# A change to a kernel

A Trainium2 kernel in raw Bass. Each change is traced through the code before it is run; then its result is given, and at the end why.

## The inputs

From the reference program:

~~~python
kernel_name = 'mk_metaformer_d4_conv_nchw128_r4_93643e'
~~~

The reference program's inputs, by name, type and shape:

~~~text
x: float32 [8, 32, 16, 16]
L0_conv_Wq: float32 [32, 32]
L0_conv_bq: float32 [32]
L0_conv_Wk: float32 [32, 32]
L0_conv_bk: float32 [32]
L0_conv_Wv: float32 [32, 32]
L0_conv_bv: float32 [32]
L0_ffn_router_w: float32 [32, 8]
L0_ffn_router_b: float32 [8]
L0_ffn_expert_w: float32 [8, 32, 32]
L0_ffn_expert_b: float32 [8, 32]
L1_conv_W: float32 [32, 32, 3, 3]
L1_ffn_gate_w: float32 [16, 32]
L1_ffn_gate_b: float32 [16]
L1_ffn_weight1: float32 [16, 33, 128]
L1_ffn_weight2: float32 [16, 129, 32]
L2_conv_Wv: float32 [32, 32]
L2_conv_bv: float32 [32]
L2_conv_Wom: float32 [32, 108]
L2_conv_bom: float32 [108]
L2_conv_Wo: float32 [32, 32]
L2_conv_gamma: float32 [32]
L2_conv_beta: float32 [32]
L2_conv_Wc: float32 [32, 32]
L2_ffn_router_w: float32 [32, 8]
L2_ffn_router_b: float32 [8]
L2_ffn_expert_w: float32 [8, 32, 32]
L2_ffn_expert_b: float32 [8, 32]
L3_conv_Wk: float32 [32, 32]
L3_conv_bk: float32 [32]
L3_conv_Wq: float32 [32, 32]
L3_conv_bq: float32 [32]
L3_conv_Wv: float32 [32, 32]
L3_conv_bv: float32 [32]
L3_conv_Wu: float32 [32, 32]
L3_conv_bu: float32 [32]
L3_conv_pos_enc: float32 [4, 3969]
L3_ffn_gate_w: float32 [16, 32]
L3_ffn_gate_b: float32 [16]
L3_ffn_weight1: float32 [16, 33, 128]
L3_ffn_weight2: float32 [16, 129, 32]
~~~

## The kernel

This version passes the check below. Parts that the changes do not touch are left out, as marked.

~~~python
import concourse.bass as bass
from concourse import mybir
from contextlib import ExitStack
B, C, HH, WW = 8, 32, 16, 16
NPIX = HH * WW
P = 128
B4 = P // C
NBH = B // B4
NT = B * NPIX // P
F = NT * C
E8 = 8
E16, HID = 16, 128
HEADS, HC = 4, 8
# ... lines 14 to 34 left out
TURNED = 8
NEAR = 12 * WW
TURNED_BY_ACT = 2
NORM_BANKS = ((0, 7), (0, 3), (0, 1), (0, 5), (5, 3), (0, 5), (0, 1), (0, 5))
FAR = 2.0 ** 100
FILL_BN = (6, 6)
# ... lines 41 to 48 stand in the diff
LINE = B * PADW
XRN = PADW * LINE
SLOT = B * NPIX
ON_ACT1 = (4, 4, 4, 4, 4, 4, 3, 3)
IN_PAIRS = (2, 1, 1, 1, 1, 1, 1, 1)
# ... lines 54 to 56 left out
def distance_jobs():
    act, one, two = [], [], []
    for g in range(8):
# ... lines 60 to 64 left out
        one += [(g, (tap,)) for tap in on_dve[paired:]]
    n, m = len(one) + len(two), len(two)
    dve = [(two if 0 < k < n - 1 and k * m // (n - 2) > (k - 1) * m // (n - 2) else one).pop(0) for k in range(n)]
# ... lines 68 to 78 left out
    at, out = 0, {}
# ... lines 80 to 84 left out
CST_SPEC = [("ident", 128), ("one", 1), ("eps6", 1), ("eps5", 1), ("zero", 1),
# ... lines 86 to 103 left out
def metaformer(nc, x_in, cst_in, wa_in, wb_in, wc_in, wd_in, out):
    fp32 = mybir.dt.float32
    ALU, ACT, AX = mybir.AluOpType, mybir.ActivationFunctionType, mybir.AxisListType
    with ExitStack() as ctx:
# ... lines 108 to 112 left out
        def view(t, col, dims, p0=0, n=P):
            if isinstance(t, tuple):
                t, first = t
                col = first + col
            if isinstance(t, Bank):
                t, col = psum, t.at + col
            w = t.shape[1]
            return bass.AP(t, p0 * w + col, [[w, n]] + [list(d) for d in dims])
        sem = lambda name: ctx.enter_context(nc.semaphore(name))
        XT, XN, XNC, YC = sb("XT", F), sb("XN", F), sb("XNC", F), sb("YC", F)
        SQ = sb("SQ", F)
        XC = sb("XC", F)
        cst, wa, wb, wc, wd = sb("cst", NCST), sb("wa", NWA), sb("wb", max(NWB, 2 * PRN)), sb("wc", NWC), sb("wd", NWD)
        s16, mean, var, sd, rstd = (sb(n, NT) for n in ("s16", "mean", "var", "sd", "rstd"))
        QC, VT = sb("QC", HEADS * F), sb("VT", F)
        VZ = sb("VZ", F)
        mx, nm, rs, den, e0 = (sb(n, 64) for n in ("mx", "nm", "rs", "den", "e0"))
        bqh = sb("bqh", HEADS)
        spare = sb("spare", 32)
        LG, EX, KEY, S1, S2, GW = (sb(n, NT * E8) for n in ("LG", "EX", "KEY", "S1", "S2", "GW"))
        Y2 = sb("Y2", F)
        RINGS = sb("RINGS", 18 * F)
        PTS, SM, YG = (RINGS, 0), (RINGS, TURNED * 512), (RINGS, 2 * TURNED * 512)
# ... lines 136 to 163 left out
        psum = ctx.enter_context(nc.psum_tensor("bank", [P, 8 * 512], fp32))
# ... lines 165 to 171 left out
        bank = [Bank(i) for i in range(8)]
# ... lines 173 to 181 left out
        ident = cv("ident", 128)
# ... lines 183 to 186 left out
        x_turned, xt_kept, bu_added = sem("x_turned"), sem("xt_kept"), sem("bu_added")
        centred, sq_made = sem("centred"), sem("sq_made")
        var_ready, sd_ready, xn_ready, xn_turned, xnc_ready = (
            sem(n) for n in ("var_ready", "sd_ready", "xn_ready", "xn_turned", "xnc_ready"))
        q_done, k_done, v_done, qc_ready, k0_ready, vt_ready, bqh_ready = (
            sem(n) for n in ("q_done", "k_done", "v_done", "qc_ready", "k0_ready", "vt_ready", "bqh_ready"))
        scored, nm_ready, p_ready, pt_done, pts_ready, pts_by_act, av_done = (
            sem(n) for n in ("scored", "nm_ready", "p_ready", "pt_done", "pts_ready", "pts_by_act", "av_done"))
        vz_clear, vz_ready = sem("vz_clear"), sem("vz_ready")
        yg_ready, yg_turned = sem("yg_ready"), sem("yg_turned")
# ... lines 197 to 206 left out
        pa_set, h_turned, ht_ready = sem("pa_set"), sem("h_turned"), sem("ht_ready")
# ... lines 208 to 218 left out
        om_done, om_used, val_done, val_used, lxa_ready, xw_ready, lxa_clear = (
            sem(n) for n in ("om_done", "om_used", "val_done", "val_used", "lxa_ready", "xw_ready", "lxa_clear"))
# ... lines 221 to 225 left out
        paired, wo_done = sem("paired"), sem("wo_done")
        smp_ready, smp_turned, sc_ready, mean_done, mean_ready, sum_ready, sum_done, cen_ready, sq_ready, sq_done, bn_ready, dc_ready = (
            sem(n) for n in ("smp_ready", "smp_turned", "sc_ready", "mean_done", "mean_ready", "sum_ready", "sum_done", "cen_ready",
                             "sq_ready", "sq_done", "bn_ready", "dc_ready"))
# ... lines 230 to 235 stand in the diff
            return tap // 3 * LINE + m * PADW + tap % 3
        def every(slot, tap):
            return view(slot, 0, [[WW, HH * B], [1, WW]]), view(XR, xr_at(tap), [[PADW, HH * B], [1, WW]])
        def every_other(slot, tap, bh):
# ... lines 240 to 269 left out
        def _(pool):
# ... lines 271 to 274 left out
            pool.memset(VZ[:, :], 0.0).then_inc(vz_clear, 1)
# ... lines 276 to 278 left out
            pool.memset(LXA[:, :], 0.0).then_inc(lxa_clear, 1)
# ... lines 280 to 288 left out
            def masked(turn, b):
                pool.wait_ge(hy_ready, B * turn + b + 1)
                for half in range(2):
                    hy = by_trio(HY, (2 * b + half) * HYN)
                    ins = pool.tensor_tensor(hy, hy, by_point(MM, 2 * b + half), ALU.mult)
                ins.then_inc(hym_ready, 1)
            def pairs(turn, b, half):
# ... lines 296 to 298 left out
                pool.tensor_tensor(second, second, first, ALU.add).then_inc(paired, 1)
            def last(turn, b, half):
                i = B * turn + b
                pool.wait_ge(prod_used, IMQ * i + 5 + half)
                pool.wait_ge(paired, 4 * i + 1 + half)
# ... lines 304 to 309 stand in the diff
                pool.tensor_tensor(sd[:, :], EX[:, 0:NT], mean[:, :], ALU.mult).then_inc(shares_ready, 1)
                pool.tensor_tensor(by_e, by_e, view(mean, 0, [[1, NT], [0, E8]]), ALU.mult).then_inc(shares_ready, 1)
                for s in range(ON_POOL):
# ... lines 313 to 318 stand in the diff
            for turn in range(2):
                rows_off(turn, 0)
                rows_off(turn, 1)
                masked(turn, 0)
                rows_off(turn, 2)
# ... lines 324 to 335 left out
            ones_row(1)
        @block.scalar
        def _(act):
            tables = [0]
            def table(func):
# ... lines 341 to 347 stand in the diff
                                   ACT.Square).then_inc(sq_made, 1)
                for bh in range(NBH):
                    act.wait_ge(var_ready, NBH * n + bh + 1)
                    act.activation(sd[:, 8 * bh:8 * bh + 8], var[:, 8 * bh:8 * bh + 8], ACT.Sqrt, scale=1.0 / C,
                                   bias=cv(eps, 1)).then_inc(sd_ready, 1)
                if NORM_SRC[n] is not None:
                    for bh in range(NBH):
                        bk, at = NORM_SRC[n][bh]
                        ins = act.activation(XT[:, bh * NPIX:(bh + 1) * NPIX], bk[:, at:at + NPIX], ACT.Copy)
                    ins.then_inc(xt_kept, 1)
            def norm(n, eps, then=None):
                deviations(n, eps)
                for bh in range(NBH):
                    act.wait_ge(xn_turned, turned(n, bh))
                    act.activation(XNC[:, bh * NPIX:(bh + 1) * NPIX], bank[NORM_BANKS[n][bh]][:, 0:NPIX],
                                   ACT.Copy).then_inc(xnc_ready, 1)
                if then is not None:
                    table(then)
            def queries0(bh):
                act.wait_ge(q_done, bh + 1)
                act.activation(QC[:, bh * NPIX:(bh + 1) * NPIX], (bank[1], bank[6])[bh][:, 0:NPIX], ACT.Identity,
                               bias=wa[:, WA["bq0"]:WA["bq0"] + 1]).then_inc(qc_ready, 1)
            def attend():
                for s in range(B):
# ... lines 372 to 383 stand in the diff
                    act.wait_ge(nm_ready, s + 1)
                    for j in range(2):
                        u, at = 2 * s + j, s * 512 + j * NEAR
                        ins = act.activation(view(SM, at, [[1, NEAR]]), view(SM, at, [[1, NEAR]]), ACT.Exp, scale=-1.0,
                                             bias=nm[:, u:u + 1], accum_out=rs[:, u:u + 1])
                    ins.then_inc(p_ready, 1)
                for bh in range(NBH):
# ... lines 391 to 396 stand in the diff
                def keep(s):
                    act.wait_ge(expert_done, turn * 8 + s + 1)
                    act.activation(view(EXB, s * 512, [[1, 512]]), bank[2 + s][:, :], ACT.Copy).then_inc(expert_kept, 1)
                keep(0)
                act.wait_ge(second_ready, turn + 1)
                act.activation(EX[:, 0:NT], var[:, :], ACT.Exp).then_inc(ex_ready, 1)
                act.wait_ge(ex_ready, 2 * turn + 1)
                act.activation(EX[:, NT:2 * NT], EX[:, 0:NT], ACT.Identity, bias=cv("one", 1)).then_inc(ex_ready, 1)
# ... lines 405 to 407 left out
                act.activation(GT[:, 0:P], bank[1][:, 0:P], ACT.Copy).then_inc(gwt_ready, 1)
            def expert_choice(turn):
# ... lines 410 to 412 left out
                table(ACT.Gelu)
                act.wait_ge(g_turned, turn + 1)
                act.activation(GT[:, :], bank[2][:, 0:NPIX], ACT.Copy).then_inc(gt_ready, 1)
                act.wait_ge(pooled, turn + 1)
                act.wait_ge(pa_set, 2 * turn + 1)
                act.activation(view(PA, 0, [[1, B], [C, E16]], n=C), view(bank[3], 0, [[E16, B], [1, E16]], n=C),
                               ACT.Copy).then_inc(pa_ready, 1)
# ... lines 420 to 422 left out
                act.activation(view(HT, 0, [[1, F]]), bank[0][:, :], ACT.Copy).then_inc(ht_ready, 1)
            act.dma_start(cst[:, 0:HEAD], cst_in[:, 0:HEAD]).then_inc(head_s, 16)
            act.wait_ge(head_s, 16)
            norm(0, "eps6", then=ACT.Exp)
# ... lines 427 to 430 left out
            norm(1, "eps5", then=ACT.Exp)
# ... lines 432 to 439 left out
            for bh in range(NBH):
                act.wait_ge(xn_turned, NBH * 2 + 2 * bh + 1)
                spread_out(lambda o, i: act.activation(o, i, ACT.Copy), bh, 0).then_inc(xr_act, 1)
# ... lines 443 to 453 left out
            table(ACT.Sqrt)
            act.wait_ge(d2_ready, 1)
            act.activation(D2[:, :], D2[:, :], ACT.Sqrt).then_inc(l2_ready, 1)
            norm(3, "eps5", then=ACT.Exp)
            expert_choice(0)
            norm(4, "eps6")
            def points_out(i):
                act.wait_ge(t_done, i + 1)
                after(act, sel_done, 9 * (i - 1))
                act.activation(view(LXT, i % 2 * NPIX, [[1, NPIX]], n=LXW), bank[7][0:LXW, 0:NPIX],
                               ACT.Copy).then_inc(lxt_ready, 1)
# ... lines 465 to 471 left out
            def rows_hat(i):
# ... lines 473 to 480 left out
                act.activation(hy, hy, ACT.Relu, scale=-1.0, bias=cv("one", 1)).then_inc(hy_ready, 1)
            def hats(i, t):
# ... lines 483 to 489 left out
                act.activation(view(HX, hx, [[1, 3 * NPIX]]), view(HX, hx, [[1, 3 * NPIX]]), ACT.Relu, scale=-1.0,
                               bias=cv("one", 1)).then_inc(hat_ready, 1)
            def deform(turn, src, src_ready, counts):
                after(act, val_done, VALUE_PIECES * turn)
                for bh in range(NBH):
                    act.wait_ge(src_ready, counts[bh])
                    act.activation(view(XW, bh * NR * NA * WW, [[NA * WW, NR], [WW, NA], [1, WW]]),
                                   view(src, bh * NPIX, [[WW, NR], [7 * WW, NA], [1, WW]]), ACT.Copy).then_inc(xw_ready, 1)
                act.wait_ge(lxa_ready, pointed(turn, 0))
                act.activation(view(MM, 0, [[KG, 2], [1, KG]]), view(bank[4], 2 * KG, [[3 * KG, 2], [1, KG]]),
                               ACT.Copy).then_inc(mm_ready, 1)
                for b in range(B):
                    i = B * turn + b
                    if b == 0:
                        points_out(i)
                        act.wait_ge(lxa_ready, pointed(turn, 1))
                        act.activation(view(MM, 2 * KG, [[KG, 2], [2 * KG, B4 - 1], [1, KG]]),
                                       view(bank[0], 2 * KG, [[512, 2], [3 * KG, B4 - 1], [1, KG]]), ACT.Copy).then_inc(mm_ready, 1)
# ... lines 508 to 518 left out
                for bh in range(NBH):
                    act.wait_ge(smp_turned, NBH * turn + bh + 1)
                    act.activation(YC[:, bh * NPIX:(bh + 1) * NPIX], bank[7 - bh][:, 0:NPIX], ACT.Copy).then_inc(sc_ready, 1)
# ... lines 522 to 526 left out
                table(ACT.Sqrt)
                act.wait_ge(sq_done, turn + 1)
                act.activation(c2[:, 1:2], bank[2][:, 0:1], ACT.Sqrt, bias=cv("eps5", 1)).then_inc(bsd_ready, 1)
# ... lines 530 to 537 left out
            norm(5, "eps5", then=ACT.Exp)
            top2(1)
            norm(6, "eps6", then=ACT.Exp)
# ... lines 541 to 554 left out
            def weights(gr):
# ... lines 556 to 558 left out
                act.activation(view(PTS, s % TURNED * 512, [[1, 512]]), turned3_bank[s % 3][:, :], ACT.Copy).then_inc(pts3_act, 1)
            for gr in range(GROUPS3):
                for i in range(4):
# ... lines 562 to 566 left out
                    if gr == 5 and i == 0:
                        act.wait_ge(av3_done, 4)
                        act.activation(view(YV, 0, [[1, NPIX]]), values3_bank[:, 0:NPIX], ACT.Copy).then_inc(yv_ready, 1)
            weights(GROUPS3 - 1)
            act.wait_ge(av3_done, 8)
            act.activation(view(YV, NPIX, [[1, NPIX]]), values3_bank[:, NPIX:F], ACT.Copy).then_inc(yv_ready, 1)
            act.wait_ge(att_turned, 1)
            act.activation(YC[:, :], bank[1][:, :], ACT.Copy).then_inc(attc_ready, 1)
            norm(7, "eps5", then=ACT.Exp)
            expert_choice(1)
            act.wait_ge(fin_turned, NBH)
            act.activation(XC[:, NPIX:F], bank[6][:, 0:NPIX], ACT.Copy).then_inc(fin_act, 1)
        @block.vector
        def _(dve):
            links = [0]
            def link(ins):
                links[0] += 1
                ins.then_inc(dve_chain, 1)
                dve.wait_ge(dve_chain, links[0])
            def tiles(t, col=0):
                return view(t, col, [[C, NT], [1, C]])
            def per_tile(t):
                return view(t, 0, [[1, NT], [0, C]])
            def norm(n, sums=None, first=0, step=1):
                half = NT // 2
                of = lambda t, bh: view(t, bh * NPIX, [[C, half], [1, C]])
                x = lambda bh: of(XT, bh) if sums is None else view(*NORM_SRC[n][bh], [[C, half], [1, C]])
                per_tile = lambda t, bh: view(t, bh * half, [[1, half], [0, C]])
                one = lambda t, bh: t[:, bh * half:(bh + 1) * half]
                for bh in range(NBH):
                    if sums is not None:
                        dve.wait_ge(sums, first + step * bh)
                    ins = dve.tensor_reduce(one(s16, bh), x(bh), AX.X, ALU.add)
                    links[0] += 1
                    ins.then_inc(dve_chain, 1)
                for bh in range(NBH):
                    dve.wait_ge(dve_chain, links[0] - 1 + bh)
                    dve.scalar_tensor_tensor(of(XN, bh), per_tile(s16, bh), -1.0 / C, x(bh), ALU.mult,
                                             ALU.add).then_inc(centred, 1)
                for bh in range(NBH):
                    dve.wait_ge(sq_made, NBH * n + bh + 1)
                    dve.tensor_reduce(one(var, bh), of(SQ, bh), AX.X, ALU.add).then_inc(var_ready, 1)
                for bh in range(NBH):
                    dve.wait_ge(sd_ready, NBH * n + bh + 1)
                    link(dve.reciprocal(one(rstd, bh), one(sd, bh)))
                    dve.tensor_tensor(of(XN, bh), of(XN, bh), per_tile(rstd, bh), ALU.mult).then_inc(xn_ready, 1)
                dve.wait_ge(xn_ready, NBH * (n + 1))
            def attend():
                def extremes(s):
                    dve.wait_ge(scored, s + 1)
                    for j in range(2):
                        u, at = 2 * s + j, s * 512 + j * NEAR
                        ins = dve.tensor_tensor_reduce(view(SM, at, [[1, NEAR]]), scores_bank[s % B4][:, j * 256:j * 256 + NEAR],
                                                       cv("mask", NEAR, j * (2 * NPIX - NEAR)), -1.0, cv("floor", 1, j), ALU.add,
# ... lines 621 to 629 left out
                dve.tensor_tensor(tiles(VT), tiles(bank[3]), view(wa, WA["bv0"], [[0, NT], [1, C]]), ALU.add).then_inc(vt_ready, 1)
# ... lines 631 to 637 left out
                dve.tensor_scalar(den[:, 0:NT], nm[:, 0:NT], 0.0, None, ALU.min).then_inc(pad_asked, 1)
                for s in range(4, B):
                    weights(s)
            def top2(turn):
                by_e = lambda t: view(t, 0, [[E8, NT], [1, E8]])
                one = lambda t: view(t, 0, [[1, NT], [0, E8]])
                keys = view(cst, CST["keys"], [[0, NT], [1, E8]])
                dve.wait_ge(routed, turn + 1)
                routes = view(bank[1], 0, [[E8, NT], [1, E8]])
                link(dve.tensor_reduce(s16[:, :], routes, AX.X, ALU.max))
                dve.tensor_tensor(by_e(LG), routes, one(s16), ALU.subtract).then_inc(gate_ready, 1)
                dve.wait_ge(gate_ready, turn + 1)
                link(dve.scalar_tensor_tensor(by_e(KEY), by_e(LG), 0.0, keys, ALU.is_ge, ALU.mult))
                link(dve.tensor_reduce(s16[:, :], by_e(KEY), AX.X, ALU.max))
                link(dve.tensor_tensor(by_e(S1), by_e(KEY), one(s16), ALU.is_equal))
                link(dve.scalar_tensor_tensor(by_e(KEY), by_e(S1), -BIG, by_e(LG), ALU.mult, ALU.add))
                dve.tensor_reduce(var[:, :], by_e(KEY), AX.X, ALU.max).then_inc(second_ready, 1)
                dve.wait_ge(second_ready, turn + 1)
                link(dve.tensor_tensor(by_e(S2), by_e(KEY), one(var), ALU.is_equal))
                link(dve.tensor_tensor(by_e(KEY), by_e(S2), keys, ALU.mult))
                dve.wait_ge(ex_ready, 2 * turn + 2)
                dve.reciprocal(mean[:, :], EX[:, NT:2 * NT]).then_inc(ratio_ready, 1)
                link(dve.tensor_reduce(s16[:, :], by_e(KEY), AX.X, ALU.max))
                link(dve.tensor_tensor(by_e(S2), by_e(KEY), one(s16), ALU.is_equal))
                dve.wait_ge(shares_ready, 2 * turn + 1)
                link(dve.tensor_tensor(by_e(GW), by_e(S2), one(sd), ALU.mult))
                dve.wait_ge(shares_ready, 2 * turn + 2)
                dve.tensor_tensor(by_e(GW), by_e(GW), by_e(S1), ALU.add).then_inc(gw_ready, 1)
                dve.wait_ge(gw_ready, turn + 1)
                for s in range(NT // 2):
# ... lines 668 to 673 left out
                    dve.tensor_tensor(view(PR, s * 512, [[256, 2], [C, E8], [1, C]]), outputs,
                                      view(GW, (s // 4 * 8 + s % 4) * E8, [[4 * E8, 2], [1, E8], [0, C]]),
                                      ALU.mult).then_inc(weighed, 1)
                for s in range(ON_POOL, NT // 2):
                    dve.wait_ge(weighed, turn * 8 + s + 1)
                    first, last = (view(PR, s * 512 + o, [[256, 2], [1, 128]]) for o in (0, 128))
                    dve.tensor_tensor(first, first, last, ALU.add).then_inc(last_halved, 1)
            def expert_choice(turn, w, at):
                dve.wait_ge(ec_logits, turn + 1)
                link(dve.max(top8[:, :], bank[1][:, 0:NPIX]))
                dve.tensor_scalar(nm[:, 0:1], top8[:, 0:1], -1.0, None, ALU.mult).then_inc(ec_max, 1)
                link(dve.match_replace(out=MK[:, :], in_to_replace=top8[:, :], in_values=bank[1][:, 0:NPIX], imm_value=NEG))
                link(dve.tensor_scalar(MK[:, :], MK[:, :], NEG, None, ALU.is_equal))
                dve.wait_ge(ec_exp, turn + 1)
                link(dve.reciprocal(den[:, 0:1], rs[:, 0:1]))
                dve.scalar_tensor_tensor(GX[:, :], PB[:, :], den[:, 0:1], MK[:, :], ALU.mult, ALU.mult).then_inc(g_ready, 1)
                dve.wait_ge(o_done, turn + 1)
                dve.tensor_tensor(view(OC, 0, [[1, E16], [E16, B]], n=C),
                                  view(bank[3], 0, [[B, E16], [1, B]], n=C),
                                  view(w, at["b2"], [[1, E16], [0, B]], n=C), ALU.add).then_inc(oc_ready, 1)
                dve.wait_ge(oc_turned, turn + 1)
                dve.tensor_tensor(view(OB, 0, [[C, B], [1, C]]), view(bank[1], 0, [[0, B], [1, C]]),
                                  view(cst, CST["ecmask"], [[1, B], [0, C]]), ALU.mult).then_inc(ob_ready, 1)
            norm(0, x_turned, 1, 0)
            dve.wait_ge(cst_s, 16)
            dve.wait_ge(wa_s, 16)
            for bh in range(NBH):
                dve.wait_ge(k_done, bh + 1)
                dve.tensor_scalar(view(K0, bh * NPIX, [[1, NPIX]]), (bank[0], bank[3])[bh][:, 0:NPIX], wa[:, WA["bk0"]:WA["bk0"] + 1],
                                  None, ALU.add).then_inc(k0_ready, 1)
            attend()
            dve.wait_ge(p_ready, B)
            dve.wait_ge(pad_ready, 1)
            by_unit = lambda t, o=0: view(t, o, [[8, 2], [1, 2], [2, 4]])
# ... lines 708 to 718 stand in the diff
            link(dve.tensor_reduce(w2s[:, :], view(RINGS, 0, [[1, 288]]), AX.X, ALU.add))
            link(dve.tensor_tensor(view(RINGS, 0, [[C, 9], [1, C]]), view(wb, WB["wf"], [[C, 9], [1, C]]),
                                   view(cst, CST["dtaps"], [[1, 9], [0, C]]), ALU.mult))
            link(dve.tensor_reduce(wsd[:, :], view(RINGS, 0, [[1, 288]]), AX.X, ALU.add))
            top2(0)
            norm(2, mixed_done, 1)
# ... lines 725 to 729 left out
            def two_larger(k):
# ... lines 731 to 734 left out
                link(dve.tensor_scalar(out, x, w[0], None, ALU.max))
                return dve.scalar_tensor_tensor(out, y, w[1], out, ALU.max, ALU.add)
# ... lines 737 to 743 left out
            for k in range(1, len(DVE_JOBS)):
# ... lines 745 to 749 left out
                if k == D2_AT:
                    dve.wait_ge(l2_done, 1)
                    link(dve.tensor_scalar(D2[:, :], bank[5][:, :], -2.0, w2s[:, 0:1], ALU.mult, ALU.add))
# ... lines 753 to 756 left out
            for bh in range(NBH):
                acc, l1, l2 = (view(t, bh * at, [[step, HH], [1, WW]]) for t, at, step in
                               ((ACC, NPIX, WW), (bank[2], WW, 2 * WW), (D2, WW, 2 * WW)))
                link(dve.scalar_tensor_tensor(acc, l1, wsd[:, 0:1], l2, ALU.subtract, ALU.subtract))
                dve.scalar_tensor_tensor(acc, acc, -1.0, l2, ALU.mult, ALU.subtract).then_inc(lo_ready, 1)
            norm(3, lo_turned, 1)
            expert_choice(0, wb, {"b2": WB["b20"]})
            dve.wait_ge(wc_s, 16)
            dve.tensor_tensor(view(base, 0, [[3 * KG, 2], [1, 3 * KG]]), view(cst, CST["geo"], [[3 * KG, 2], [1, 3 * KG]]),
                              view(wc, WC["bom"], [[0, 2], [1, 3 * KG]]), ALU.add).then_inc(base_ready, 1)
            dve.wait_ge(base_ready, 1)
            norm(4, ec_out, 1, 0)
            def first_points(turn, bk, half_step, b, count):
# ... lines 770 to 772 left out
                def columns_of(a):
                    for half in range(2):
                        ins = dve.tensor_tensor(view(LXA, (2 * b + half) * LXW + a, [[2 * LXW, count], [32, 3], [NA, 12]]),
                                                view(AM, (2 * b + half) * KG, [[2 * KG, count], [12, 3], [1, 12]]),
                                                view(bk, half * half_step, [[3 * KG, count], [12, 3], [1, 12]]), ALU.add)
                    return ins
                link(dve.tensor_scalar(am, ly, 8.0, FAR, ALU.is_ge, ALU.mult))
                columns_of(0)
                for half in range(2):
                    ins = dve.scalar_tensor_tensor(view(LY, (2 * b + half) * KG, [[2 * KG, count], [1, KG]]),
                                                   view(AM, (2 * b + half) * KG, [[2 * KG, count], [1, KG]]), -7.0 / FAR,
                                                   view(bk, half * half_step + KG, [[3 * KG, count], [1, KG]]), ALU.mult, ALU.add)
                link(ins)
                link(dve.tensor_scalar(am, ly, 8.0, FAR, ALU.is_lt, ALU.mult))
                columns_of(1).then_inc(lxa_ready, 1)
            def offsets(turn, half):
                dve.wait_ge(om_done, 6 * turn + 5 + half)
                dve.tensor_tensor(view(OM, (2 * B4 + half) * KG, [[2 * B * KG, 3], [2 * KG, B4], [1, KG]]),
                                  view(bank[half], 0, [[KG, 3], [3 * KG, B4], [1, KG]]),
                                  view(base, half * 3 * KG, [[KG, 3], [0, B4], [1, KG]]), ALU.add).then_inc(om_used, 1)
                dve.wait_ge(om_used, 2 * turn + half + 1)
            def points(b, count):
# ... lines 795 to 798 left out
                link(dve.tensor_scalar(flat(AM), flat(LY), 8.0, None, ALU.is_ge))
                dve.scalar_tensor_tensor(lxa[0], twelves(AM), BIG, twelves(LX), ALU.mult, ALU.add)
                link(dve.scalar_tensor_tensor(flat(LY), flat(AM), -7.0, flat(LY), ALU.mult, ALU.add))
                link(dve.tensor_scalar(flat(AM), flat(AM), -1.0, 1.0, ALU.mult, ALU.add))
                dve.scalar_tensor_tensor(lxa[1], twelves(AM), BIG, twelves(LX), ALU.mult, ALU.add).then_inc(lxa_ready, 1)
            def values(turn):
                dve.wait_ge(val_done, VALUE_PIECES * turn + 1)
                dve.tensor_tensor(view(VB, 0, [[NR, VALS], [1, NR]]), view(bank[2], 0, [[1, VALS], [VALS, NR]]),
                                  view(wc, WC["bval"], [[1, VALS], [0, NR]]), ALU.add).then_inc(val_used, 1)
            def value_piece(turn, piece):
                first, end = VALUE_ROWS[piece:piece + 2]
                dve.wait_ge(val_done, VALUE_PIECES * turn + piece + 2)
                dve.tensor_tensor(view(VB, B4 * COLS + first, [[NR, VALS], [1, end - first]]),
                                  view(bank[7], 0, [[1, VALS], [VALS, end - first]]),
                                  view(wc, WC["bval"], [[1, VALS], [0, end - first]]), ALU.add).then_inc(val_used, 1)
            def sample(i, t, half):
# ... lines 815 to 818 left out
                dve.tensor_tensor(view(prd(i, half), t * TRIO, [[3 * COLS, GP], [6 * NR, CG], [1, 6 * NR]]),
                                  view(bank[q % 2 * 2], 0, [[512, GP], [6 * NR, CG], [1, 6 * NR]]),
                                  view(HY, (i % B * 2 + half) * HYN + t * 3 * G * NR, [[6 * NR, GP], [0, CG], [1, 6 * NR]]),
                                  ALU.mult).then_inc(prod_used, 1)
            def sums(i, half, part):
                bh, b4 = divmod(i % B, B4)
                at = bh * NPIX + half * P + b4 * C
                if half and i % B < B - 1:
                    dve.wait_ge(paired, 4 * i + 4)
                    c = part * (C // 2)
                    ins = dve.tensor_reduce(view(SMT, at + c, [[1, C // 2]]),
                                            view(prd(i, half), TRIO + c * 3 * NR, [[3 * NR, C // 2], [1, 3 * NR]]), AX.X, ALU.add)
# ... lines 831 to 833 left out
                if part == 2:
                    dve.wait_ge(paired, 4 * i + 3 + half)
                    ins = dve.tensor_reduce(view(SMT, at, [[1, C // 2]]),
                                            view(prd(i, half), TRIO, [[3 * NR, C // 2], [1, 3 * NR]]), AX.X, ALU.add)
# ... lines 838 to 843 left out
                dve.tensor_reduce(view(SMT, at + c, [[1, C // 4]]),
                                  view(prd(i, half), TRIO + c * 3 * NR, [[3 * NR, C // 4], [TRIO, 2], [1, 3 * NR]]), AX.XY,
                                  ALU.add)
            def deform(turn):
                if turn == 0:
                    dve.wait_ge(lxa_clear, 1)
                first_points(turn, bank[4], 3 * KG, 0, 1)
                first_points(turn, bank[0], 512, 1, B4 - 1)
                values(turn)
# ... lines 853 to 870 left out
                dve.tensor_scalar(c1[:, 0:1], bank[3][:, 0:1], -1.0, None, ALU.mult).then_inc(mean_ready, 1)
                dve.wait_ge(mean_ready, turn + 1)
                for bh in range(NBH):
                    dve.wait_ge(sq_ready, NBH * turn + bh + 1)
                    dve.tensor_scalar(ACC[:, bh * NPIX:(bh + 1) * NPIX], bank[4 - 4 * bh][:, 0:NPIX], c1[:, 0:1],
                                      wc[:, WC["gamma"]:WC["gamma"] + 1], ALU.add, ALU.mult).then_inc(cen_ready, 1)
                dve.wait_ge(cen_ready, NBH * (turn + 1))
                dve.wait_ge(bsd_ready, turn + 1)
                dve.reciprocal(c1[:, 2:3], c2[:, 1:2]).then_inc(bn_ready, 1)
# ... lines 880 to 882 left out
            for bh in range(NBH):
                half = lambda t: t[:, bh * NPIX:(bh + 1) * NPIX]
                link(dve.tensor_scalar(half(ACC), half(ACC), c1[:, 2:3], wc[:, WC["beta"]:WC["beta"] + 1], ALU.mult, ALU.add))
                dve.tensor_tensor(half(YC), half(ACC), half(XNC), ALU.add).then_inc(yc_ready, 1)
            norm(5, wc_done, 1)
            top2(1)
            norm(6, mixed_done, 3)
            dve.wait_ge(wd_s, 16)
            dve.tensor_scalar(bqh[:, :], cv("hm", HEADS), wd[:, WD["bq1"]:WD["bq1"] + 1], None, ALU.mult)\
               .then_inc(bqh_ready, 1)
            dve.wait_ge(k_done, 3)
            dve.tensor_scalar(view(KC, 0, [[1, F]]), bank[6][:, :], wd[:, WD["bk1"]:WD["bk1"] + 1], None, ALU.add).then_inc(kc_ready, 1)
            dve.wait_ge(v_done, 2)
            dve.wait_ge(km_clear, 1)
            by_head = lambda t, o, step: view(t, o, [[HC, HEADS], [step, NT], [1, HC]])
            dve.tensor_tensor(view(VM, 0, [[F + HC, HEADS], [C, NT], [1, HC]]), by_head(bank[5], 0, C),
                              by_head(wd, WD["bv1"], 0), ALU.add).then_inc(vm_ready, 1)
            dve.wait_ge(xt_kept, 6)
            dve.tensor_tensor(tiles(XT), tiles(XT), view(wd, WD["bu1"], [[0, NT], [1, C]]), ALU.add).then_inc(bu_added, 1)
            def extremes(s):
# ... lines 903 to 905 left out
                for j in range(2):
                    u, at = 2 * s + j, s % 6 * 512 + j * 256
                    ins = dve.tensor_tensor_reduce(view(SM3, at, [[1, 256]]), scores3_bank[i][:, j * 256:j * 256 + 256],
                                                   view(wd, WD["rel"] + (j * HEADS + h) * NPIX, [[1, NPIX]]),
                                                   -1.0, -NEG, ALU.add, ALU.min, nm[:, u:u + 1])
# ... lines 911 to 924 left out
            link(dve.reciprocal(den[:, :], rs[:, :]))
            dve.wait_ge(yv_turned, 1)
            for bh in range(NBH):
                for j in range(2):
                    at = (2 * bh + j) * P
                    ins = dve.tensor_tensor(view(Y2, at, [[C, B4], [HC, HEADS], [1, HC]]),
                                            view(bank[0], at, [[C, B4], [HC, HEADS], [1, HC]]),
                                            view(den, 32 * bh + j, [[2, B4], [8, HEADS], [0, HC]]), ALU.mult)
            ins.then_inc(att_ready, 1)
            norm(7, u_done, 1, 0)
# ... lines 935 to 938 left out
        def _(pe):
            def turn4(dst, src, s):
                for g in range(4):
                    ins = pe.transpose(dst[:, g * P:(g + 1) * P], src[:, g * P:(g + 1) * P], ident)
                ins.then_inc(s, 1)
            def keep_warm(bk, count):
                for _ in range(count):
                    pe.matmul(bk[:, 0:P], ident, ident, start=True, stop=True)
            def residual(bk, col, x0, n):
                pe.matmul(bk[:, col:col + n], ident, XT[:, x0:x0 + n], start=True, stop=False, skip_group_check=True)
            def norm(n):
                keep_warm(bank[NORM_BANKS[n][1]], FILL[n])
                for bh in range(NBH):
                    pe.wait_ge(xn_ready, NBH * n + bh + 1)
                    for half in range(2):
                        g = 2 * bh + half
                        ins = pe.transpose(bank[NORM_BANKS[n][bh]][:, half * P:(half + 1) * P],
                                           XN[:, g * P:(g + 1) * P], ident)
                    ins.then_inc(xn_turned, 1)
            def w_(t, at, n=P, p0=0, np_=P):
                return t[p0:p0 + np_, at:at + n]
            def project(t, at, banks, spare_bank):
# ... lines 961 to 967 left out
                keep_warm(spare_bank, FILL_KEYS)
            def attend():
# ... lines 970 to 981 left out
                def turn(s):
                    pe.wait_ge(p_ready, s + 1)
                    if s == 2:
                        pe.wait_ge(vt_ready, 1)
                    if s > 2:
                        copied = s - 3
                        if copied == TURNED_BY_ACT:
                            pe.wait_ge(pts_by_act, 1)
                        else:
                            pe.wait_ge(pts_ready, copied + 1 - (copied > TURNED_BY_ACT))
                    dst = turned_bank[s % 3]
                    for part in range(3):
                        ins = pe.transpose(dst[:, part * P:(part + 1) * P], view(SM, s * 512 + part * P, [[1, P]]), ident)
                    ins.then_inc(pt_done, 1)
                def values(bh):
                    pe.wait_ge(pts_ready, 3 + 4 * bh)
                    pe.wait_ge(pts_by_act, 1)
                    pe.wait_ge(vz_ready, 2)
                    for j in range(2):
                        for own in (True, False):
                            for b4 in range(B4):
                                ins = pe.matmul(values_bank[bh][C * b4:C * b4 + C, j * P:(j + 1) * P],
                                                view(VT if own else VZ, ((2 * bh + j) * B4 + b4) * C, [[1, C]]),
# ... lines 1005 to 1010 stand in the diff
                              stop=True).then_inc(k_done, 1)
                def queries0(bh):
                    pe.matmul((bank[1], bank[6])[bh][:, 0:NPIX], w_(wa, WA["q0"]), XNC[:, bh * NPIX:(bh + 1) * NPIX], start=True,
                              stop=True).then_inc(q_done, 1)
# ... lines 1015 to 1018 left out
                queries0(1)
                pe.wait_ge(k0_ready, 2)
                for g in range(4):
                    ins = pe.matmul(bank[3][:, g * P:(g + 1) * P], XNC[:, g * P:(g + 1) * P], w_(wa, WA["v0"]), start=True, stop=True)
# ... lines 1023 to 1033 stand in the diff
                          skip_group_check=True)
                for g in range(4):
                    pe.wait_ge(xnc_ready, 2 * nx - 1 + g // 2)
                    ins = pe.matmul(bank[1][:, g * 32:g * 32 + 32], XNC[:, g * P:(g + 1) * P], w_(w, at["r"], 32),
                                    start=False, stop=True, skip_group_check=True)
# ... lines 1039 to 1050 left out
                if turn:
                    pe.wait_ge(xt_kept, 5)
                for bh in range(NBH):
                    residual(moe_out[bh][0], 0, bh * NPIX, NPIX)
                keep_warm(bank[0], FILL_GATES)
                experts(1)
                pe.wait_ge(gw_ready, turn + 1)
                pe.transpose(bank[1][:, 0:P], GW[:, :], ident).then_inc(gw_turned, 1)
# ... lines 1059 to 1062 left out
                for pair in range(4):
                    keep_warm(bank[0], FILL_PAIR[pair])
# ... lines 1065 to 1069 left out
                    for e in range(E8 // 2):
                        ins = pe.matmul(view(moe_out[bh][0], at_col, [[P, 2], [C, 2], [1, C]]), ident,
# ... lines 1072 to 1075 left out
            def gate_bias(w, gb):
                for bk in (bank[1], bank[3]):
                    pe.matmul(bk[:, 0:NPIX], view(w, gb, [[1, P]], n=1), view(cst, CST["one"], [[0, NPIX]], n=1), start=True,
                              stop=False, skip_group_check=True)
            def expert_choice(turn, w, at, nx):
# ... lines 1081 to 1086 left out
                if turn:
                    pe.wait_ge(xt_kept, 7)
                    for g in range(4):
                        pe.matmul(bank[(7, 6)[g // 2]][:, g % 2 * P:(g % 2 + 1) * P], XT[:, g * P:(g + 1) * P], ident,
                                  start=(g % 2 == 0), stop=False, skip_group_check=True)
                else:
                    pe.wait_ge(xt_kept, 3)
                    residual(bank[7], 0, 0, F)
                keep_warm(bank[5], FILL_EC)
                pe.wait_ge(g_ready, turn + 1)
                for half in range(2):
                    ins = pe.transpose(bank[2][:, half * P:(half + 1) * P], GX[:, half * P:(half + 1) * P], ident)
                ins.then_inc(g_turned, 1)
                keep_warm(bank[5], FILL_HOP)
                pe.wait_ge(gt_ready, turn + 1)
                for b in range(B):
                    for half in range(2):
                        t = b // 4 * 8 + half * 4 + b % 4
                        ins = pe.matmul(bank[3][0:C, b * E16:(b + 1) * E16], XN[:, t * C:(t + 1) * C],
# ... lines 1106 to 1108 left out
                keep_warm(bank[5], FILL_HOP)
# ... lines 1110 to 1117 left out
                keep_warm(bank[5], FILL_HOP)
                pe.wait_ge(h_ready, turn + 1)
                for q in range(4):
                    ins = pe.transpose(bank[0][:, q * P:(q + 1) * P], view(HB, q * HID, [[1, HID]]), ident)
                ins.then_inc(h_turned, 1)
                keep_warm(bank[5], FILL_HOP)
# ... lines 1124 to 1128 left out
                keep_warm(bank[5], FILL_HOP)
                pe.wait_ge(oc_ready, turn + 1)
                pe.transpose(bank[1][:, 0:C], OC[:, :], cst[0:C, CST["ident"]:CST["ident"] + C]).then_inc(oc_turned, 1)
                keep_warm(bank[5], FILL_HOP)
# ... lines 1133 to 1142 left out
                    ins.then_inc(ec_out, 1)
            pe.wait_ge(head_s, 16)
            pe.wait_ge(x_in_s, 16 * NBH)
            turn4(bank[4], XC, x_turned)
            norm(0)
# ... lines 1148 to 1157 stand in the diff
            keep_warm(bank[NORM_BANKS[2][1]], FILL[2])
            for bh in range(NBH):
                pe.wait_ge(xn_ready, NBH * 2 + bh + 1)
                for pair in range(2):
                    for j in range(2):
                        for half in range(2):
                            t = 8 * bh + 4 * half + 2 * pair + j
                            for copy in range(4):
                                ins = pe.matmul(view(bank[(0, 1, 3, 4)[2 * bh + pair]], j * NPIX + half * P, [[1, P]],
                                                     C * copy, C), XN[:, t * C:(t + 1) * C], ident, start=True, stop=True,
                                                skip_group_check=True)
                    ins.then_inc(xn_turned, 1)
            keep_warm(bank[5], FILL_SPREAD)
# ... lines 1171 to 1201 left out
            pe.wait_ge(xt_kept, 2)
            for bh in range(NBH):
                residual(halves_out[bh][0], 0, bh * NPIX, NPIX)
            for bh in range(NBH):
                pe.wait_ge(lo_ready, bh + 1)
                for half in range(2):
                    g = 2 * bh + half
                    ins = pe.matmul(halves_out[bh][0][:, half * P:(half + 1) * P], ACC[:, g * P:(g + 1) * P], ident,
# ... lines 1210 to 1212 left out
            norm(3)
            expert_choice(0, wb, {"gw": WB["gw0"], "w1": WB["w10"], "w2": WB["w20"]}, 3)
            def based():
                pe.wait_ge(base_ready, 1)
                pe.matmul(bank[4][:, 0:6 * KG], ident, base[:, :], start=True, stop=False, skip_group_check=True)
                for half in range(2):
                    pe.matmul(bank[half][:, 0:9 * KG], ident, view(base, half * 3 * KG, [[0, 3], [1, 3 * KG]]), start=True, stop=False,
                              skip_group_check=True)
            based()
            norm(4)
            pe.wait_ge(wc_s, 16)
            def turn_points(turn, b):
# ... lines 1225 to 1229 left out
                for half in range(2):
                    ins = pe.transpose(bank[7][0:LXW, half * P:(half + 1) * P], view(LXA, (b * 2 + half) * LXW, [[1, LXW]]), ident)
# ... lines 1232 to 1257 left out
            def deform(turn, src):
# ... lines 1259 to 1263 left out
                def values(bh, bk, first, end):
                    pe.wait_ge(xw_ready, NBH * turn + bh + 1)
                    for r in range(first, end):
                        at = VALS * (r - first if bh else r)
                        for g in range(G):
                            ins = pe.matmul(view(bk, at, [[1, VALS]], 32 * g, 32),
                                            view(XW, (bh * NR + r) * NA * WW, [[1, NA * WW]]),
                                            w_(wc, WC["val"] + VALS * g, VALS), start=True, stop=True, skip_group_check=True)
                    return ins
# ... lines 1273 to 1276 left out
                values(0, bank[2], 0, 4)
                turn_points(turn, 0)
                values(0, bank[2], 4, NR).then_inc(val_done, 1)
# ... lines 1280 to 1285 left out
                keep_warm(bank[7], FILL_HATS)
# ... lines 1287 to 1292 left out
                for n in range(IMQ * B):
                    products(turn, n)
                    if n >= IMQ * (B - 1):
                        keep_warm(bank[7], FILL_LAST)
# ... lines 1297 to 1300 left out
                    if n in values_at:
                        piece = values_at[n]
                        pe.wait_ge(lxt_ready, B * turn + piece + 4)
                        values(1, bank[7], *VALUE_ROWS[piece:piece + 2]).then_inc(val_done, 1)
                def parts(bh):
# ... lines 1306 to 1310 left out
                    for half in range(2):
                        g = 2 * bh + half
                        ins = pe.transpose(bank[7 - bh][:, half * P:(half + 1) * P], SMT[:, g * P:(g + 1) * P], ident)
# ... lines 1314 to 1343 left out
            pe.wait_ge(xt_kept, 4)
# ... lines 1345 to 1446 left out
    for half in range(2):
# ... lines 1448 to 1541 left out
    for half in range(2):
        q = half * P + p
        at = (pix[None] // WW - q[:, None] // WW + HH - 1) * span + pix[None] % WW - q[:, None] % WW + WW - 1
# ... lines 1545 to 1565 left out
~~~

## The check

Each version is built for the chip and then run in the instruction-level simulator with its race detector on. The run must end, and the outputs must be finite and agree with the reference within bounds. A version can fail by a data race, a semaphore race, a deadlock, NaN or inf, wrong values, a read of memory that it has not written, or a refusal by the build. The simulator fills memory that was never written with NaN and refuses most reads of bytes that still belong to an earlier tile. The race detector takes semaphore waits and drains, with what follows from them, as order. Queue order serves between TensorE's matmuls and transposes, except in the row-tile case below; on another engine it does not order a compute instruction's write after an earlier compute instruction's read, whatever the distance. It also counts as data races, when nothing orders them, two engines on one PSUM bank and 32-partition quadrant, reads included; two matmuls from different row tiles of one tiling mode into one bank and quadrant; and two Pool instructions in which different Q7 cores both read or both write the same 16 partitions, the cores being counted from each operand's start partition. A wait on an engine's compute instruction covers its earlier compute instructions. Most reads of SBUF or PSUM bytes last written under another tensor's name are refused, padding included.

## Change 1, to the kernel above

~~~diff
--- before.py
+++ after.py
@@ -41,8 +41,9 @@
 FILL_LAST = 1
 FILL_TAIL, FILL_HATS = 12, 2
 FILL_KEYS = 3
+FILL_TURN, FILL_VALUES = 3, 2
 FILL_GATES, FILL_PAIR, ON_POOL = 3, (0, 2, 2, 0), 6
-FILL, FILL_EC = (13, 18, 12, 6, 5, 9, 12, 8), 2
+FILL, FILL_EC = (13, 12, 12, 6, 5, 9, 12, 8), 2
 FILL_HOP, FILL_PROB, FILL_DRAIN = 2, 8, 3
 GROUPS3 = 8
 ON_ACT = 2
@@ -230,6 +231,7 @@
         bsd_ready, yc_ready, wc_done = (sem(n) for n in ("bsd_ready", "yc_ready", "wc_done"))
         fin_turned, fin_dve, fin_act = sem("fin_turned"), sem("fin_dve"), sem("fin_act")
         block = ctx.enter_context(nc.Block())
+        yg_bank = (bank[4], bank[5])
         def turned(n, bh):
             return NBH * n + (NBH if n > 2 else 0) + bh + 1
         def xr_at(tap, m=0):
@@ -304,6 +306,14 @@
                 n = TRIO if half and b + 1 < B else TRIO // GP
                 second, third = (view(prd(i, half), t * TRIO, [[1, n]]) for t in (1, 2))
                 pool.tensor_tensor(second, second, third, ALU.add).then_inc(paired, 1)
+            def other_values():
+                pool.wait_ge(vz_clear, 1)
+                pool.wait_ge(lxa_clear, 1)
+                pool.wait_ge(vt_ready, 1)
+                for j in range(2):
+                    mine, other = (view(t, at * B4 * C, [[2 * B4 * C, 2], [1, B4 * C]], 64 * j, 64)
+                                   for t, at in ((VZ, j), (VT, 1 - j)))
+                    pool.tensor_copy(mine, other).then_inc(vz_ready, 1)
             def top2(turn):
                 by_e = view(S1, 0, [[E8, NT], [1, E8]])
                 pool.wait_ge(ratio_ready, turn + 1)
@@ -313,6 +323,7 @@
                     pool.wait_ge(weighed, turn * 8 + s + 1)
                     first, last = (view(PR, s * 512 + o, [[256, 2], [1, 128]]) for o in (0, 128))
                     pool.tensor_tensor(first, first, last, ALU.add).then_inc(halved, 1)
+            other_values()
             pool.wait_ge(pa_set, 2)
             top2(0)
             pool.wait_ge(cst_s, 16)
@@ -341,7 +352,8 @@
                 act.activation(spare[:, tables[0]:tables[0] + 1], cv("one", 1), func)
                 tables[0] += 1
             def deviations(n, eps):
-                table(ACT.Sqrt)
+                if n != 1:
+                    table(ACT.Sqrt)
                 for bh in range(NBH):
                     act.wait_ge(centred, NBH * n + bh + 1)
                     act.activation(SQ[:, bh * NPIX:(bh + 1) * NPIX], XN[:, bh * NPIX:(bh + 1) * NPIX],
@@ -372,12 +384,6 @@
                     if s == 1:
                         queries0(1)
                     if s == B4:
-                        act.wait_ge(vz_clear, 1)
-                        act.wait_ge(vt_ready, 1)
-                        for j in range(2):
-                            mine, other = (view(t, at * B4 * C, [[2 * B4 * C, 2], [1, B4 * C]], 64 * j, 64)
-                                           for t, at in ((VZ, j), (VT, 1 - j)))
-                            act.activation(mine, other, ACT.Copy).then_inc(vz_ready, 1)
                         act.wait_ge(pt_done, TURNED_BY_ACT + 1)
                         act.activation(view(PTS, TURNED_BY_ACT * 512, [[1, 3 * P]]),
                                        turned_bank[TURNED_BY_ACT % 3][:, 0:3 * P], ACT.Copy).then_inc(pts_by_act, 1)
@@ -391,6 +397,7 @@
                     if bh:
                         act.wait_ge(pad_asked, 1)
                         act.activation(e0[:, 0:NT], den[:, 0:NT], ACT.Exp).then_inc(pad_ready, 1)
+                        table(ACT.Sqrt)
                     act.wait_ge(av_done, bh + 1)
                     act.activation(view(YG, bh * NPIX, [[1, NPIX]]), values_bank[bh][:, 0:NPIX], ACT.Copy).then_inc(yg_ready, 1)
             def top2(turn):
@@ -708,11 +715,26 @@
             link(dve.tensor_tensor(by_unit(e0), by_unit(e0), view(cst, CST["npad"], [[0, 2], [1, 2], [0, 4]]), ALU.mult))
             link(dve.tensor_tensor(e0[:, 0:NT], e0[:, 0:NT], rs[:, 0:NT], ALU.add))
             link(dve.reciprocal(view(den, 0, [[8, 2], [4, 2], [1, 4]]), by_unit(e0)))
-            dve.wait_ge(yg_turned, 1)
-            link(dve.tensor_tensor(tiles(Y2), tiles(bank[4]), per_tile(den), ALU.mult))
-            dve.wait_ge(xt_kept, 1)
-            link(dve.tensor_tensor(XT[:, :], XT[:, :], Y2[:, :], ALU.add))
-            norm(1)
+            per_half = lambda t, bh: view(t, bh * NT // 2, [[1, NT // 2], [0, C]])
+            one = lambda t, bh: t[:, bh * NT // 2:(bh + 1) * NT // 2]
+            for bh in range(NBH):
+                at = bh * NPIX
+                x, y, xn = (view(t, at, [[C, NT // 2], [1, C]]) for t in (XT, Y2, XN))
+                dve.wait_ge(yg_turned, bh + 1)
+                link(dve.tensor_tensor(y, view(yg_bank[bh], 0, [[C, NT // 2], [1, C]]), per_half(den, bh), ALU.mult))
+                dve.wait_ge(xt_kept, 1)
+                link(dve.tensor_tensor(x, x, y, ALU.add))
+                link(dve.tensor_reduce(one(s16, bh), x, AX.X, ALU.add))
+                dve.scalar_tensor_tensor(xn, per_half(s16, bh), -1.0 / C, x, ALU.mult, ALU.add).then_inc(centred, 1)
+            for bh in range(NBH):
+                dve.wait_ge(sq_made, NBH + bh + 1)
+                dve.tensor_reduce(one(var, bh), view(SQ, bh * NPIX, [[C, NT // 2], [1, C]]), AX.X, ALU.add).then_inc(var_ready, 1)
+            for bh in range(NBH):
+                xn = view(XN, bh * NPIX, [[C, NT // 2], [1, C]])
+                dve.wait_ge(sd_ready, NBH + bh + 1)
+                link(dve.reciprocal(one(rstd, bh), one(sd, bh)))
+                dve.tensor_tensor(xn, xn, per_half(rstd, bh), ALU.mult).then_inc(xn_ready, 1)
+            dve.wait_ge(xn_ready, NBH * 2)
             dve.wait_ge(wb_s, 16)
             link(dve.tensor_tensor(view(RINGS, 0, [[1, 288]]), wb[:, WB["wf"]:WB["wf"] + 288],
                                    wb[:, WB["wf"]:WB["wf"] + 288], ALU.mult))
@@ -1005,6 +1027,12 @@
                                                 view(PTS, (B4 * bh + b4) * 512 + (2 * j if own else 1) * P, [[1, P]]),
                                                 start=own, stop=not own, skip_group_check=True)
                     ins.then_inc(av_done, 1)
+                def yg_half(bh):
+                    pe.wait_ge(yg_ready, bh + 1)
+                    for half in range(2):
+                        g = 2 * bh + half
+                        ins = pe.transpose(yg_bank[bh][:, half * P:(half + 1) * P], view(YG, g * P, [[1, P]]), ident)
+                    ins.then_inc(yg_turned, 1)
                 def keys0(bh):
                     pe.wait_ge(xnc_ready, bh + 1)
                     pe.matmul((bank[0], bank[3])[bh][:, 0:NPIX], w_(wa, WA["k0"]), XNC[:, bh * NPIX:(bh + 1) * NPIX], start=True,
@@ -1023,11 +1051,18 @@
                 ins.then_inc(v_done, 1)
                 turn(0)
                 scores(1)
-                for s in range(1, B):
+                for s in range(1, B4):
                     turn(s)
-                    if s == 4:
-                        values(0)
+                keep_warm(bank[6], FILL_TURN)
+                turn(4)
+                values(0)
+                for s in range(5, B):
+                    turn(s)
+                yg_half(0)
+                keep_warm(bank[7], FILL_VALUES)
                 values(1)
+                keep_warm(bank[7], FILL_VALUES)
+                yg_half(1)
             def top2(turn, w, at, nx):
                 ones = view(cst, CST["one"], [[0, P]], n=1)
                 pe.matmul(bank[1][:, 0:P], ones, view(w, at["rb"], [[0, NT], [1, E8]], n=1), start=True, stop=False,
@@ -1148,10 +1183,6 @@
             pe.wait_ge(cst_s, 16)
             pe.wait_ge(wa_s, 16)
             attend()
-            pe.wait_ge(yg_ready, 2)
-            for g in range(4):
-                ins = pe.transpose(bank[4][:, g * P:(g + 1) * P], view(YG, g * P, [[1, P]]), ident)
-            ins.then_inc(yg_turned, 1)
             norm(1)
             pe.wait_ge(wb_s, 16)
             top2(0, wb, {"r": WB["r0"], "rb": WB["rb0"], "eb": WB["eb0"], "ew": WB["ew0"]}, 2)
~~~

### Trace

1. Hunks in order.
- Constants: `FILL_TURN, FILL_VALUES = 3, 2`; `FILL[1]` goes from 18 to 12.
- `yg_bank = (bank[4], bank[5])`.
- Pool gains `other_values()`: waits `vz_clear`, `lxa_clear`, `vt_ready`, two `tensor_copy` from VT into VZ, each raising `vz_ready`.
- Pool calls it before `pool.wait_ge(pa_set, 2)`.
- ACT `deviations` skips `table(ACT.Sqrt)` for n = 1.
- ACT loses the VT to VZ copies and its waits on `vz_clear` and `vt_ready`.
- ACT `attend` gains `table(ACT.Sqrt)` at bh = 1.
- DVE: Y2, XT and norm 1 done per half from `yg_bank[bh]`; semaphores `yg_turned`, `xt_kept`, `centred`, `sq_made`, `var_ready`, `sd_ready`, `xn_ready`.
- PE gains `yg_half(bh)`: two transposes of YG into `yg_bank[bh]`.
- PE `attend` order: turns 1 to 3, warm bank 6, turn 4, `values(0)`, turns 5 to 7, `yg_half(0)`, warm bank 7, `values(1)`, warm bank 7, `yg_half(1)`.
- PE loses the four transposes into bank 4 and the wait `yg_ready >= 2`.

2. Pool copies, shapes. `B4 * C` = 128, F = 512. For j = 0 both views start at partition 0 with 64 partitions: `mine` is VZ columns 0-127 and 256-383, `other` is VT columns 128-255 and 384-511. For j = 1 both start at partition 64: VZ columns 128-255 and 384-511, VT columns 0-127 and 256-383. These are the views ACT used. VT and VZ are made by `sb`, so GpSimd has no PSUM operand. Values and bounds hold.

3. Are the copies ordered after their writers? `pool.memset(VZ[:, :], 0.0).then_inc(vz_clear, 1)` is met by `pool.wait_ge(vz_clear, 1)`. The LXA memset is met by `lxa_clear >= 1`, which also covers earlier Pool instructions. VT's printed writer raises `vt_ready`, waited at 1. Any Pool instructions between the LXA memset and the call would be in left-out lines.

4. Do the two copies conflict by the Q7 rule? No wait stands between them. The Trainium skill, GPSIMD Engine Reference, gives core k partitions 16k to 16k+15 and warns that consecutive Pool instructions are no barrier between cores. The check counts cores from each operand's start partition: copy 0 has cores 0-3 on partitions 0-63, copy 1 has cores 0-3 on 64-127. The rule needs the same 16 partitions read by both or written by both, and the two partition sets are disjoint in VT and in VZ. The pair is clean.

5. The neighbours after copy 1 matter more. In copy 1 core 0 reads and writes partitions 64-79, core 1 80-95, and so on. Any 128-partition Pool instruction has core 4 on partitions 64-79. The rule as stated names partitions, not bytes, so such an instruction conflicts with copy 1 unless ordered. The added `lxa_clear` wait, which protects no byte the copies touch, separates copy 1 in this way from the earlier full-width memset. The next printed full-width instruction is `pool.tensor_tensor(sd[:, :], EX[:, 0:NT], mean[:, :], ALU.mult)` in `top2(0)`, reading and writing partitions 64-127 from cores 4-7.

6. Is that instruction ordered after copy 1? Pool never waits on `vz_ready`. It waits `pa_set >= 2` and `ratio_ready >= 1`. The chain: both copies raise `vz_ready` to 2; PE `values` waits `pe.wait_ge(vz_ready, 2)`; `av_done` gates ACT's YG copies; `yg_ready` gates `yg_half`; `yg_turned` gates DVE; DVE later raises `ratio_ready` in `top2(0)`. Each link is a semaphore wait, so the order follows. The source of `pa_set` is left out. The suspicion closes on `pool.wait_ge(ratio_ready, turn + 1)`.

7. `vz_ready` and deadlock. Two increments, one waiter at 2, as before. Pool needs `vt_ready`, which needs `v_done` from PE before `turn(0)`; no printed line on that path waits on Pool after the call. The `pa_set` wait after the call comes behind the copies, so it does not block them. ACT's lost `vt_ready` wait: at s = 4 it reads `turned_bank[2]` after `pt_done >= 3`, and `turn(2)` itself waits `vt_ready >= 1`, so that order survives.

8. `table`. One call leaves `deviations(1)` and one enters `attend`, so `tables[0]` counts the same and each call writes its own column of `spare`. It reads `cv("one", 1)`, loaded under `head_s`. Between it and the Sqrt come Copy and Square only; the compiler places loads where needed. No new shared byte.

9. `yg_half(0)` writes bank 4 columns 0-255 after `yg_ready >= 1`. Previously the write waited for `yg_ready >= 2`, hence after `av_done >= 2` and every DVE and ACT copy of turned weights. Now it is issued after `turn(7)`, which waits `p_ready >= 8` and `pts_ready >= 4` (copied = 4, 4 + 1 - 1). `p_ready >= 8` follows `nm_ready >= 8`, so all score-bank reads are finished. Copies of turns 5, 6, 7 are not covered: they read `turned_bank[2]`, `[0]`, `[1]`. If bank 4 is a turned bank, this write races a read and destroys data. From printed lines, banks 0, 1, 3, 6 hold keys, queries and values, bank 4 held x until `xt_kept`. The definitions of `turned_bank`, `values_bank` and `scores_bank` are left out.

10. `yg_half(1)` writes bank 5 after `yg_ready >= 2`, which follows `values(1)` with `pts_ready >= 7` and ACT's last read of `values_bank[1]`. All attention reads are covered. DVE reads bank 4 at bh = 0 while PE runs `values(1)` and warms bank 7; a clash needs `values_bank[1]` to be bank 4, again unseen.

11. Warm-ups. `keep_warm(bank[6], 3)` follows `turn(3)` (`p_ready >= 4`, `pts_ready >= 1`). ACT's `queries0(1)` read bank 6 at s = 1, covered by `p_ready >= 4` on the same engine, and scores 0-3 are read. `keep_warm(bank[7], 2)` follows `yg_ready >= 1` and then `values(1)`; NORM_BANKS[0] read bank 7 long before, under `xnc_ready`. The second warm-up would overwrite results if `values_bank[1]` were bank 7; no printed line assigns it.

12. DVE half loop. bh = 0 uses columns 0-255 and `den` 0-7; bh = 1 uses 256-511 and `den` 8-15 with bank 5 column 0, matching g = 2, 3. `yg_turned` rises 1, 2 and is waited at 1, 2. Each read after write has a `link` or a semaphore wait that covers it. `centred` goes 3, 4, as `deviations(1)` waits; `sq_made` 3, 4; `sd_ready` 3, 4; `xn_ready` ends at 4. XN was last read by PE `norm(0)` and ACT Square, both behind `yg_turned`. s16 reads of norm 0 precede linked DVE work. The later `keep_warm(bank[3], 12)` and transposes into banks 0 and 3 avoid banks 4 and 5, whose reads finish before `xn_ready`.

13. Weighing. No printed line yields a certain fault. The riskiest new accesses are copy 1 on Pool, closed before by `lxa_clear >= 1` and after by `ratio_ready >= 1` through `vz_ready >= 2`, and the early write of bank 4, closed for score reads by `pe.wait_ge(p_ready, s + 1)` at s = 7. The remaining risk is a bank conflict on banks 4, 6 or 7, or an unseen Pool neighbour, either a data race. The forecast is a pass.

Verdict before the run: it passes the check (chance of passing: 62 in 100).

### Result

The version passed the check. It also gave the right result on a Trainium2 chip.

## Why change 1 passed

A near version failed with a data race:

~~~text
RaceCondition: Serialization hazard (Pool instruction with Q7 core 4 writing SBUF partitions 64-79 then Pool instruction with Q7 core 0 writing SBUF partitions 64-79): the earlier instruction is Pool instruction #9 and engine Pool is only synchronized with Pool instructions through #8 when the current instruction issues; two Q7 cores both reading, or both writing, the same 16 SBUF partitions at the same time can corrupt data and hang the Pool engine (seen on trn2 hardware). Make the Pool engine wait for the earlier instruction's completion before it issues the current one.
Earlier instruction:
[cut]
~~~

From that version to this one:

~~~diff
--- before.py
+++ after.py
@@ -309,4 +309,5 @@
             def other_values():
                 pool.wait_ge(vz_clear, 1)
+                pool.wait_ge(lxa_clear, 1)
                 pool.wait_ge(vt_ready, 1)
                 for j in range(2):
~~~

The weakest place is the second `pool.tensor_copy(mine, other)` in `other_values`. For j = 1 both views start at partition `64 * j` = 64. With cores counted from the operand's start partition, core 0 writes partitions 64-79. A 128-partition Pool write has core 4 on those partitions. The rule comes from the check and the message: two different Q7 cores must not both read, or both write, the same 16 partitions unordered, whatever the bytes. The Trainium skill, GPSIMD Engine Reference, adds that consecutive Pool instructions are no barrier between cores.

`pool.wait_ge(lxa_clear, 1)` closes this. It waits for `pool.memset(LXA[:, :], 0.0)` and so covers earlier Pool instructions, although the copies never touch LXA. The near version lacks only this line. Its message names core 4 and then core 0 writing partitions 64-79, with Pool synchronized through #8 and the earlier instruction #9. That instruction's text is cut. It comes after the VZ memset, which `vz_clear` covers, and the added wait removes the race, so it is the LXA memset or a Pool write in the left-out lines between the two memsets; `lxa_clear` covers either. The hazard is real on trn2. In the kernel before the change the copies ran on ScalarE, where no Q7 core is involved.

On the later side, `pool.wait_ge(ratio_ready, turn + 1)` follows `pe.wait_ge(vz_ready, 2)` through a chain of waits, so the full-width instructions of `top2(0)` come after both copies.

The trace in hindsight. Step 5 decided it: it placed core 0 of the second copy on partitions 64-79 against core 4 of a full-width instruction, and named `lxa_clear` as the separating wait. The near version's message shows that pair of cores. Step 6 closed the later side.

Step 3 left unseen Pool instructions open. Steps 9, 10 and 11 rested on the left-out `turned_bank`, `values_bank` and `scores_bank`, and step 11 assumed that the unprinted DVE `weights` does not read bank 6. The pass settles these doubts for the race detector: no conflict on banks 4, 5, 6 or 7, and no unordered Pool neighbour. The chip run gave the right result.

To carry over. When a Pool instruction is added whose operand starts at a partition other than 0, count its Q7 cores from that start and check that every earlier and later Pool instruction with another core on the same 16 partitions, both reading or both writing, is separated from it by a semaphore wait or an explicit drain, even where the two touch different tensors.
